# A change to a kernel

A Trainium2 kernel in raw Bass for eight cores. Each change is traced through the code before it is run; then its result is given, and at the end why.

## The inputs

From the reference program:

~~~python
kernel_name = 'mk_seq_preln_d1_jaxref_r2_bf8abe'
_drawn_inputs = setup_inputs
def setup_inputs(seed: int=0):
    np.random.seed(seed)
    _w = jnp.asarray
    def _L0_attn_setup():
        import jax, jax.numpy as jnp
        import numpy as np
        import math
        B, T, E, H = (4, 1024, 512, 16)
        D = E // H
        rng = jax.random.key(seed)
        k1, k2, k3, k4, k5 = jax.random.split(rng, 5)
        scale_w = 1.0 / math.sqrt(E)
        return {'query': jax.random.normal(k1, (B, T, E), jnp.float32), 'key': jax.random.normal(k2, (B, T, E), jnp.float32), 'value': jax.random.normal(k3, (B, T, E), jnp.float32), 'in_proj_weight': jax.random.normal(k4, (3 * E, E), jnp.float32) * scale_w, 'out_proj_weight': jax.random.normal(k5, (E, E), jnp.float32) * scale_w}
    _L0_attn_in = _L0_attn_setup()
    def _L0_ffn_setup():
        import jax, jax.numpy as jnp
        import numpy as np
        from jax import lax
        T, B, I, M, O = (128, 64, 512, 512, 512)
        def _xavier(key, shape):
            fan_out, fan_in = shape
            limit = float(np.sqrt(6.0 / (fan_in + fan_out)))
            return jax.random.uniform(key, shape, jnp.float32, -limit, limit)
        key = jax.random.key(seed)
        ks = jax.random.split(key, 9)
        x = jax.random.normal(ks[0], (T, B, I), jnp.float32)
        return {'x': x, 'wf': _xavier(ks[1], (M, I)), 'uf': _xavier(ks[2], (M, M)), 'bf': jnp.zeros((M,), jnp.float32), 'wi': _xavier(ks[3], (M, I)), 'ui': _xavier(ks[4], (M, M)), 'bi': jnp.zeros((M,), jnp.float32), 'wc': _xavier(ks[5], (M, I)), 'uc': _xavier(ks[6], (M, M)), 'bc': jnp.zeros((M,), jnp.float32), 'wo': _xavier(ks[7], (O, I)), 'uo': _xavier(ks[8], (O, M)), 'bo': jnp.zeros((O,), jnp.float32), 'in_c': jnp.zeros((M,), jnp.float32)}
    _L0_ffn_in = _L0_ffn_setup()
    _d = {'L0_attn_query': _L0_attn_in['query'], 'L0_attn_key': _L0_attn_in['key'], 'L0_attn_value': _L0_attn_in['value'], 'L0_attn_in_proj_weight': _L0_attn_in['in_proj_weight'], 'L0_attn_out_proj_weight': _L0_attn_in['out_proj_weight'], 'L0_ffn_wf': _L0_ffn_in['wf'], 'L0_ffn_uf': _L0_ffn_in['uf'], 'L0_ffn_bf': _L0_ffn_in['bf'], 'L0_ffn_wi': _L0_ffn_in['wi'], 'L0_ffn_ui': _L0_ffn_in['ui'], 'L0_ffn_bi': _L0_ffn_in['bi'], 'L0_ffn_wc': _L0_ffn_in['wc'], 'L0_ffn_uc': _L0_ffn_in['uc'], 'L0_ffn_bc': _L0_ffn_in['bc'], 'L0_ffn_wo': _L0_ffn_in['wo'], 'L0_ffn_uo': _L0_ffn_in['uo'], 'L0_ffn_bo': _L0_ffn_in['bo'], 'L0_ffn_in_c': _L0_ffn_in['in_c']}
    _x0 = _d['L0_attn_query']
    _d['L0_attn_query'] = jax.random.normal(jax.random.fold_in(jax.random.key(seed), 1), (8, 1024, 512), dtype=_x0.dtype)
    del _x0
    return _d
def setup_inputs(seed=0):
    import zlib
    import numpy as np
    out = dict(_drawn_inputs(seed))
    spreads = {'L0_ffn_bf': (0.0, 0.795),
     'L0_ffn_bi': (0.0, 0.713),
     'L0_ffn_bc': (0.0, 0.1),
     'L0_ffn_bo': (0.0, 0.1),
     'L0_ffn_in_c': (0.0, 0.8)}
    factors = {}
    for name, (base, spread) in spreads.items():
        noise = np.random.default_rng([zlib.crc32(name.encode()), seed]).standard_normal(out[name].shape)
        drawn = base * np.exp(spread * noise) if base else spread * noise
        out[name] = jnp.asarray(drawn.astype(out[name].dtype))
    for name, factor in factors.items():
        out[name] = (out[name] * factor).astype(out[name].dtype)
    return out
~~~

## The kernel

This version passes the check below. Parts that the changes do not touch are left out, as marked.

~~~python
from contextlib import ExitStack
import numpy as np
import concourse.bass as bass
from concourse import mybir
ALU = mybir.AluOpType
ACT = mybir.ActivationFunctionType
AX_X = mybir.AxisListType.X
F32 = mybir.dt.float32
# ... lines 9 to 15 stand in the diff
H, D = 16, 32
NQ = T // CORES
TT = T // P
OWN = NQ // TT
EC = E // P
HG = P // D
# ... lines 22 to 31 left out
W_TOP = 4.0
FF_TOP = 4096.0
# ... lines 34 to 36 left out
LAG = 3
WORK, MAXB, SCB, PVB = 0, 3, 5, 7
WORK_BANKS = MAXB - WORK
FF_ORDER = ("wo", "wf", "wi", "uf", "ui", "wc", "uc", "uo")
FF = len(FF_ORDER)
# ... lines 42 to 50 stand in the diff
        "ln2_turn": (2, 2)}
KEYS_AT = {0: ((0, 0), (0, 1)), 1: ((1, 0),), 2: ((1, 1),)}
VALUES_AT = {3: ((0, 0),), 4: ((0, 1),), 5: ((1, 0),), 6: ((1, 1),)}
STATS_AT, MOMENTS_OUT_AT, MOMENTS_IN_AT, CHUNKS_AT = (-9, -8, -1, 0), 2, 6, (12, 14, 20, 28)
LOAD_FIRST_AT, LOAD_AFTER = (2, 4), 6
CHUNK_STAGES = ((0, "center"), (3, "scale"), (4, "chunk_high"), (5, "remainder"))
THIRD_STATS_AT, THIRD_LATER, THIRD_CHUNKS_AT = (6, 7, 9, 10), 8, (17, 19, 25, 27)
SECOND_AT = {-2: (("center", 0), ("scale", 0), ("center", 1), ("center", 3)),
             -1: (("chunk_high", 0), ("scale", 1), ("remainder", 0), ("center", 2)),
             0: (("chunk_high", 1), ("scale", 2), ("remainder", 1), ("scale", 3)), 1: (("chunk_high", 2), ("remainder", 2)),
             2: (("chunk_high", 3),), 3: (("remainder", 3), ("fill_ones", None))}
ENDING = {(6, 0): (("load_ff", 0),), (4, 0): (("load_ff", 1),), (4, 3): tuple(("load_x2", b) for b in range(B - 2)),
          (3, 4): (("load_ff", 2),), (3, 5): (("output_x", 0),), (2, 0): (("output_x_copy", 0),),
          (2, 2): (("output_x", 1), ("output_x_copy", 1)), (2, 3): (("output_x", 2), ("output_x_copy", 2), ("load_x2", B - 2)),
          (2, 5): (("output_x", 3), ("output_x_copy", 3)), (1, 0): (("output_x", 4), ("output_x_copy", 4)),
          (1, 1): (("output_x", 5), ("output_x_copy", 5)), (1, 2): (("output_x", 6), ("output_x_copy", 6)), (1, 3): (("state_start",),), (1, 4): (("gate_x", 0, 0),),
# ... lines 67 to 69 left out
def normalisation():
    at = {}
    def put(unit, *step):
        at.setdefault(unit, []).append(step)
    for b in range(2, B):
# ... lines 75 to 81 left out
        for e, first in enumerate(chunks):
            put(start + (LOAD_FIRST_AT[e] if e < 2 else chunks[e - 2] + LOAD_AFTER), "load_chunk", b, e)
            for after, stage in CHUNK_STAGES:
                put(start + first + after, stage, b, e)
    return at
def timeline():
    steps = []
    def add(*step):
        steps.append(step)
# ... lines 91 to 93 left out
    def second_batch(at):
        for stage, e in SECOND_AT.get(at, ()):
            add(stage, *(1, e)[:1 if e is None else 2])
    def weights(r):
        add("weight_tops", r)
# ... lines 99 to 101 left out
    def first_tiles(half, *stages):
        for t in range(half * TT // 2, (half + 1) * TT // 2):
            for stage in stages:
                add(stage, t)
# ... lines 106 to 115 left out
    first_tiles(0, "first_turn", "first_copy")
    first_tiles(1, "first_normalise", "first_high")
    keys(0, 0)
    first_tiles(1, "first_low")
    add("keys_low", 0, 0)
# ... lines 121 to 127 stand in the diff
    weights(2)
    add("queries", 0)
    add("weight_tops", 3)
    add("queries_low", 0)
# ... lines 132 to 134 left out
    add("shift_rows", 2)
# ... lines 136 to 140 left out
    for t in range(TT):
# ... lines 142 to 146 left out
        if t == TT - 1:
            add("max_rows", 0)
# ... lines 149 to 166 left out
    for n in range(GROUPS):
        b, g = divmod(n, NG)
        for u in range(UNITS):
# ... lines 170 to 210 left out
            if u == 7 and n + 1 < GROUPS:
                add("max_rows", n + 1)
            if lows:
                add("piece_low", lows.pop(0))
            if tops and u in TOPS_AT and (n, u) not in TOPS_SKIP:
                add("piece_top", tops.pop(0))
                if not tops:
                    add("piece_reduce")
                    scale_at = unit_index(n, u) + SCALE_LATER
            elif not tops and unit_index(n, u) == scale_at:
                add("piece_scale")
            elif splits and not tops and unit_index(n, u) > scale_at and u in SPLITS_AT:
# ... lines 223 to 229 left out
    last_tail = [(stage, B - 1) for stage in TAIL]
# ... lines 231 to 234 left out
    for t in range(B):
# ... lines 236 to 255 left out
        if t == 1:
            add("output_x", B - 1)
            add("output_x_copy", B - 1)
    add("output_c")
    for b in range(B):
        add("output", b)
    return steps
TIMELINE = timeline()
# ... lines 264 to 270 stand in the diff
    return uses
USE = work_uses()
FILLED_BY = list(USE)
def build(nc, a):
    with ExitStack() as ctx:
        ctx.enter_context(nc.allow_non_contiguous_dma(reason="means and scales of 8 tokens a partition"))
        def sb(name, shape, dt):
            return ctx.enter_context(nc.sbuf_tensor(name, shape, dt))
        def sem(name):
            return ctx.enter_context(nc.semaphore(name))
        def slots(name, count=2):
            return [sem(f"{name}{s}") for s in range(count)]
# ... lines 283 to 300 left out
        piece = sb("piece", [P, 2 * E], F32)
        piece_parts = sb("piece_parts", [P, 2, HL, E], F16)
        p32 = sb("p32", [P, 2, HG, NQ], F32)
        mask_q = sb("mask_q", [P, T], BF16)
# ... lines 305 to 310 stand in the diff
        m32 = sb("m32", [P, HG], F32)
        mparts = sb("mparts", [P, HG, D], F16)
        o_raw = sb("o_raw", [P, H, VW], F32)
        l_inv = sb("l_inv", [P, H], F32)
# ... lines 315 to 321 left out
                                                 ("mean2", "diff", "dev", "diff2", "dev_all", "var"))
        token_moments = sb("token_moments", [P, 2, TT], F32)
        power = sb("power", [P, TT], F32)
        stats2 = sb("stats2", [P, 6], F32)
# ... lines 326 to 336 stand in the diff
        bias = sb("bias", [P, GATES, EC], F32)
        gate_bias = sb("gate_bias", [P, GATES, EC], F32)
        c_start = sb("c_start", [P, EC], F32)
        w_in_v = w_in[:, :].rearrange("p (l e f) -> p l e f", l=HL, e=EC)
# ... lines 341 to 364 left out
        zx_slots = [ks[:, slot * HG * T:slot * HG * T + B * E].bitcast(F32).rearrange("p (b e) -> p b e", b=B // 2)
                    for slot in ((GROUPS - 3) % K_SLOTS, (GROUPS - 2) % K_SLOTS)]
# ... lines 367 to 375 left out
        ps = ctx.enter_context(nc.psum_tensor("ps", [P, 8, E], F32))
        made, mask_loaded, masks_made, misc_loaded = sem("made"), sem("mask_loaded"), sem("masks_made"), sem("misc_loaded")
        own = sem("own")
        xs_first_loaded, xt_first_loaded = slots("xs_first_loaded", TT // 2), slots("xt_first_loaded", EC)
        first_normed, first_high, first_low, first_turned = sem("first_normed"), sem("first_high"), slots("first_low"), slots("first_turned")
        xs_loaded, stats_done, var_done = slots("xs_loaded"), sem("stats_done"), sem("var_done")
        moments_done, moments_stored, moments_loaded = sem("moments_done"), sem("moments_stored"), sem("moments_loaded")
# ... lines 383 to 388 stand in the diff
        q_high, q_done, q_stacked = sem("q_high"), sem("q_done"), sem("q_stacked")
        v_high, v_done = sem("v_high"), sem("v_done")
        max_ready, max_read, max_split, max_in = sem("max_ready"), sem("max_read"), sem("max_split"), sem("max_in")
        scores_ready, exp_done, p_done, values_done = sem("scores_ready"), sem("exp_done"), sem("p_done"), sem("values_done")
        heads_copied, heads_normed = sem("heads_copied"), sem("heads_normed")
        parts_high, parts_done, turned_done = sem("parts_high"), sem("parts_done"), sem("turned_done")
# ... lines 395 to 401 stand in the diff
        x2_loaded, x1_loaded = slots("x2_loaded", B), sem("x1_loaded")
        bo_loaded = sem("bo_loaded")
        z_ready, gates_done, c_done, zx_done = sem("z_ready"), sem("gates_done"), sem("c_done"), sem("zx_done")
        state_done, pre_done, h_done = sem("state_done"), sem("pre_done"), sem("h_done")
        out_done, out_stored = slots("out_done"), sem("out_stored")
        def bank_of(use):
            return WORK + use % WORK_BANKS
        def work(use):
            return ps[:, bank_of(use), :]
# ... lines 411 to 420 left out
        def turned_tile(t):
            return work(USE["first_turn", t]).bitcast(F16).rearrange("p (l e t) -> p l e t", l=HL, e=EC)
        def run(stages):
            for stage, *at in TIMELINE:
                if stage in stages:
                    stages[stage](*at)
# ... lines 427 to 430 left out
        def _(sp):
# ... lines 432 to 531 left out
            def ln2_turn(b):
                sp.wait_ge(turned_done, 2 * b + 2)
                sp.dma_start(x2_dram[b], turned[:, :, :, :].rearrange("p l e q -> p (l e q)")).then_inc(x2_stored, 16)
            def load_ff(part):
# ... lines 536 to 540 left out
                if part == 0:
                    sp.wait_ge(scaled, chunk_index(B, 0))
                    load("wo", w_out2, w_out_loaded)
                    sp.wait_ge(work_ready, USE["keys", (B - 1) * NG - 1, 1] + 1)
                    sp.wait_ge(work_ready, USE["values_in", B - 2, TT - 1] + 1)
                    load("wf", w_gates[0], w_gates_loaded[0])
                    load("wi", w_gates[1], w_gates_loaded[1])
                    sp.wait_ge(work_ready, USE["queries", B - 1] + 1)
                    load("uf", u_gates[0], u_gates_loaded[0])
                if part == 1:
                    sp.wait_ge(work_ready, USE["values_in", B - 1, TT - 1] + 1)
                    load("ui", u_gates[1], u_gates_loaded[1])
                if part == 2:
                    sp.wait_ge(work_ready, USE["keys", GROUPS - 1, 1] + 1)
# ... lines 555 to 567 left out
            def output(b):
                sp.wait_ge(out_done[b % 2], b // 2 + 1)
                sp.dma_start(a["out"][b], x1_all[:, b]).then_inc(out_stored, 16)
            run({"first_loads": first_loads, "first_low": first_low_, "weight_low": weight_low,
# ... lines 572 to 575 left out
                 "ln2_turn": ln2_turn, "load_ff": load_ff, "load_x2": load_x2, "output": output})
            sp.wait_ge(out_stored, 16 * B)
        @block.tensor
        def _(pe):
            def take(use):
                if use < WORK_BANKS:
                    return
                stage, *at = FILLED_BY[use - WORK_BANKS]
                if stage == "first_turn":
                    pe.wait_ge(first_turned[at[0] % 2], at[0] // 2 + 1)
                if stage == "keys":
                    pe.wait_ge(k_done, 2 * at[0] + at[1] + 1)
                if stage == "queries":
                    pe.wait_ge(q_done, at[0] + 1)
                if stage == "values_in":
                    pe.wait_ge(v_done, at[0] * TT + at[1] + 1)
                if stage == "max_rows":
                    pe.wait_ge(max_in, at[0] + 1)
                if stage == "heads_turn":
                    pe.wait_ge(turned_done, 2 * at[0] + 1)
                if stage == "project_out":
                    pe.wait_ge(x1_done, at[0] + 1)
                if stage == "ln2_turn":
# ... lines 599 to 604 stand in the diff
                        last = nc.tensor.matmul(out, lhs(x, e), rhs(y, e),
                                                start=start and e == 0 and k == 0,
                                                stop=stop and e == EC - 1 and k == len(PASSES) - 1,
                                                skip_group_check=True)
                return last
            def turn_parts(use, part):
                bank = work(use).bitcast(F16)
                for l in range(HL):
                    for e in range(EC):
                        at = (l * EC + e) * P
                        last = nc.tensor.transpose(bank[:, at:at + P], part(l, e), ident16[:, :])
                last.then_inc(work_ready, 1)
# ... lines 617 to 622 left out
            def first_turn(t):
                use = USE["first_turn", t]
                take(use)
                pe.wait_ge(made, MADE_FIRST)
                pe.wait_ge(first_low[t % 2], t // 2 + 1)
                turn_parts(use, lambda l, e: first_parts[:, t, l, e * P:(e + 1) * P])
            def queries(b):
                use = USE["queries", b]
                take(use)
                pe.wait_ge(w_done, 2)
                xn_until(b, EC - 1)
                for m in range(NG):
                    last = three_pass(work(use)[:, m * NQ:(m + 1) * NQ].rearrange("p (t q) -> p t q", t=TT),
# ... lines 636 to 638 left out
                last.then_inc(work_ready, 1)
            def keys(n, half, part):
                b, m = divmod(n, NG)
                use = USE["keys", n, half]
                if part == 0:
                    take(use)
                    pe.wait_ge(w_done, 1)
                xn_until(b, 2 * part + 1, (half + 1) * TT // 2)
                last = three_pass(work(use), lambda l, e: w_in_v[:, l, e, E + m * P:E + (m + 1) * P],
                                  lambda l, e: xn_v[:, b % 2, l, e, half * HALF:(half + 1) * HALF],
                                  part == 0, part == 1, range(2 * part, 2 * part + 2))
                if part == 1:
                    last.then_inc(work_ready, 1)
            def values_in(b, t, part):
                use = USE["values_in", b, t]
                if part == 0:
                    take(use)
                    pe.wait_ge(w_done, 3)
                xn_until(b, 2 * part + 1)
                last = three_pass(work(use), lambda l, e: xn_v[:, b % 2, l, e, t * P:(t + 1) * P],
                                  lambda l, e: w_in_v[:, l, e, 2 * E:3 * E],
                                  part == 0, part == 1, range(2 * part, 2 * part + 2))
                if part == 1:
                    last.then_inc(work_ready, 1)
# ... lines 663 to 674 left out
            def max_rows(n):
                use = USE["max_rows", n]
                take(use)
                if n == 0:
                    pe.wait_ge(made, MADE_FIRST)
                pe.wait_ge(max_split, n + 1)
                for h in range(HG):
                    last = nc.tensor.matmul(work(use)[3 * D:P, h * NQ:(h + 1) * NQ], mparts[:, h, :], ident16[:, :],
                                            start=h == 0, stop=h == HG - 1, tile_position=(0, 3 * D),
                                            skip_group_check=True)
                last.then_inc(work_ready, 1)
            def scores(n, u):
# ... lines 687 to 692 left out
                if n < K_SLOTS and u == 0:
                    pe.wait_ge(made, MADE_SHIFTS[n])
# ... lines 695 to 700 left out
                nc.tensor.matmul(bank[:, :, 0:OWN], identb[:, :], mask_t[:, :, :], start=False, stop=True,
                                 skip_group_check=True).then_inc(scores_ready, 1)
            def values(n, u):
                b, g = divmod(n, NG)
                pe.wait_ge(p_done, unit_index(n, u) + 1)
                if u == 0 and n in (0, NG):
                    pe.wait_ge(made, MADE_ALL if n else MADE_ONES)
# ... lines 708 to 712 left out
                for h in range(HG):
                    for l in range(HL):
                        last = nc.tensor.matmul(bank[:, h], pt_v[:, u, l, h, :], v_v[:, b % 2, u, g * HG + h, :],
                                                start=(u, h, l) == (0, 0, 0),
                                                stop=(u, h, l) == (UNITS - 1, HG - 1, HL - 1), skip_group_check=True)
                last.then_inc(values_done, 1)
# ... lines 719 to 722 left out
            def heads_turn(b):
                turn(USE["heads_turn", b], 2 * b + 1)
            def ln2_turn(b):
                turn(USE["ln2_turn", b], 2 * b + 2)
            def project_out(b):
                use = USE["project_out", b]
                take(use)
                pe.wait_ge(turned_done, 2 * b + 1)
                pe.wait_ge(w_done, 4)
                three_pass(work(use), lambda l, e: turned[:, l, e, :], lambda l, e: w_o1[:, l, e, :],
                           True, True).then_inc(work_ready, 1)
            def gate_bank(m):
                return ps[:, MAXB + m, :]
# ... lines 736 to 751 left out
            def gate_c(t, m):
                pe.wait_ge(c_done, EC * (t + 1))
                for g in range(GATES):
                    if t == 0 and m == 0:
                        pe.wait_ge(u_gates_loaded[g], 16)
                    last = three_pass(gate_bank(m)[:, g * NQ:(g + 1) * NQ],
                                      lambda l, e: u_gates[g][:, l, e, m * P:(m + 1) * P],
                                      lambda l, e: c_parts[:, t % 2, l, e, :], False, g == GATES - 1)
                last.then_inc(z_ready, 1)
            def output_x(b):
                use = USE["output_x", b]
                take(use)
                pe.wait_ge(w_out_loaded, 16)
                pe.wait_ge(x2_loaded[b], 16)
                three_pass(work(use), lambda l, e: x2[:, b, l, e, :], lambda l, e: w_out2[:, l, e, :],
                           True, True).then_inc(work_ready, 1)
            def output_c():
                use = USE["output_c",]
                take(use)
                pe.wait_ge(u_out_loaded, 16)
                for e in range(EC):
                    pe.wait_ge(c_done, EC * B + e + 1)
                    last = three_pass(work(use), lambda l, e: c_parts[:, B % 2, l, e, :], lambda l, e: u_out2[:, l, e, :],
                                      True, True, (e,))
                last.then_inc(work_ready, 1)
# ... lines 777 to 783 stand in the diff
                act.wait_ge(work_ready, use + 1)
            def weight_split(r):
                act.wait_ge(w_scaled, r + 1)
                for i in range(ROUNDS[r][0], min(ROUNDS[r][1], 4)):
                    if by_gpsimd(i):
                        nc.scalar.activation(w_raw[i], w_raw[i], ACT.Copy, scale=scale[:, i:i + 1]).then_inc(w_in_place, 1)
                        act.wait_ge(w_in_place, i // 3 + 1)
                        nc.scalar.activation(w_parts[i][:, 0], w_raw[i], ACT.Copy).then_inc(w_high, 1)
                    else:
                        nc.scalar.activation(w_parts[i][:, 0], w_raw[i], ACT.Copy, scale=scale[:, i:i + 1]
                                             ).then_inc(w_high, 1)
            def masks():
                act.wait_ge(misc_loaded, 32)
                for g in range(GATES):
                    nc.scalar.activation(gate_bias[:, g], bias[:, g], ACT.Copy, scale=SIGMOID_HALF[g])
# ... lines 799 to 804 left out
            def first_copy(t):
                if t % 2:
                    return
                filled(USE["first_turn", t])
                nc.scalar.activation(xn_v[:, 0, :, :, t * P:(t + 1) * P], turned_tile(t), ACT.Copy).then_inc(first_turned[0], 1)
            def chunk_high(b, e):
                k = chunk_index(b, e)
                act.wait_ge(scaled, k + 1)
                if b >= 2 and e == 0:
                    act.wait_ge(work_ready, USE["keys", (b - 1) * NG - 1, 1] + 1)
                nc.scalar.activation(xn_v[:, b % 2, 0, e], chunk_at(b, e), ACT.Copy).then_inc(xn_high, 1)
            def queries(b):
                filled(USE["queries", b])
                if b:
                    act.wait_ge(q_stacked, 16 * STACK_DMAS * b)
                nc.scalar.activation(qstage[:, 0], work(USE["queries", b]).rearrange("p (m q) -> p m q", m=NG),
                                     ACT.Copy).then_inc(q_high, 1)
            def keys(n, half, part):
                if part == 0:
                    return
                use = USE["keys", n, half]
                filled(use)
                if n and half == 0:
                    act.wait_ge(k_stacked, 16 * STACK_DMAS * n)
                nc.scalar.activation(kstage_v[:, 0, half * HALF:(half + 1) * HALF], work(use), ACT.Copy
                                     ).then_inc(k_high, 1)
            def values_in(b, t, part):
                if part == 0:
                    return
                use = USE["values_in", b, t]
                filled(use)
# ... lines 836 to 841 left out
            def max_rows(n):
# ... lines 843 to 847 left out
            def scores(n, u):
# ... lines 849 to 854 left out
                else:
                    act.wait_ge(made, MADE_ZEROS)
# ... lines 857 to 880 left out
            def turn(use):
                filled(use)
                nc.scalar.activation(turned[:, :, :, :].rearrange("p l e q -> p (l e q)"), work(use).bitcast(F16), ACT.Copy
                                     ).then_inc(turned_done, 1)
            def heads_turn(b):
                if b:
                    act.wait_ge(x2_stored, 16 * b)
                turn(USE["heads_turn", b])
            def ln2_turn(b):
                act.wait_ge(x1_done, b + 1)
                turn(USE["ln2_turn", b])
            def piece_high_part(i):
                k = PIECES + i
                act.wait_ge(ff_scaled, 1)
# ... lines 895 to 898 left out
                nc.scalar.activation(piece_parts[:, i % 2, 0], piece_v[:, k % 2], ACT.Copy,
                                     scale=ff_scale[:, which:which + 1]).then_inc(piece_high, 1)
            def gate_c(t, m):
# ... lines 902 to 905 left out
                for g in range(GATES):
                    last = nc.scalar.activation(gates[:, count % 2, g], ps[:, MAXB + m, g * NQ:(g + 1) * NQ], ACT.Tanh,
                                                bias=gate_bias[:, g, m:m + 1], scale=gate_scale[:, g:g + 1])
                last.then_inc(gates_done, 1)
            def output_x_copy(b):
                use = USE["output_x", b]
                filled(use)
                if b % (B // 2) == 0:
                    act.wait_ge(scores_ready, unit_index(GROUPS - 2 + b // (B // 2), 0))
                nc.scalar.activation(zx[b], work(use), ACT.Copy).then_inc(zx_done, 1)
            def output(b):
# ... lines 917 to 920 left out
            run({"masks": masks, "first_high": first_high_, "first_copy": first_copy,
                 "weight_split": weight_split, "chunk_high": chunk_high, "queries": queries, "keys": keys,
                 "values_in": values_in, "max_rows": max_rows, "scores": scores, "heads_copy": heads_copy,
                 "heads_high": heads_high, "ln2_high": ln2_high, "heads_turn": heads_turn, "ln2_turn": ln2_turn,
                 "piece_high": piece_high_part, "gate_c": gate_c, "output_x_copy": output_x_copy, "output": output})
        @block.gpsimd
        def _(pool):
            def constants():
                nc.gpsimd.memset(power[:, :], -0.5).then_inc(made, 1)
# ... lines 930 to 946 stand in the diff
            def fill_probabilities():
                pool.wait_ge(stats_done, 2 * TT)
                nc.gpsimd.memset(pt[:, :].bitcast(F32), 0.0).then_inc(made, 1)
            def fill_ones(b):
                if b == 0:
                    pool.wait_ge(work_ready, USE["first_turn", TT - 1] + 1)
                else:
# ... lines 954 to 963 stand in the diff
                pool.wait_ge(made, MADE_FIRST)
                nc.gpsimd.tensor_tensor(token_moments[:, 1, some], var[:, some], power[:, some], ALU.pow).then_inc(moments_done, 1)
            def first_low_(t):
                if t % 2:
# ... lines 968 to 977 left out
            def token_moments_(b):
                pool.wait_ge(var_done, b + 2)
                pool.wait_ge(made, MADE_FIRST)
                nc.gpsimd.tensor_tensor(token_moments[:, 1], var[:, :], power[:, :], ALU.pow).then_inc(moments_done, 1)
# ... lines 982 to 1000 left out
                count = unit_index(n, u)
                pool.wait_ge(exp_done, count + 1)
                nc.gpsimd.tensor_tensor(pt_v[:, u, 1, :, u * OWN:NQ], p32[:, count % 2, :, 0:NQ - u * OWN],
                                        pt_v[:, u, 0, :, u * OWN:NQ], ALU.subtract).then_inc(p_done, 1)
# ... lines 1005 to 1013 stand in the diff
                pool.wait_ge(x1_loaded, 16)
                pool.wait_ge(h_done, b + 1)
# ... lines 1016 to 1024 stand in the diff
            def after(instruction):
                instruction.then_inc(own, 1)
                links[0] += 1
                dve.wait_ge(own, links[0])
            def filled(use):
                dve.wait_ge(work_ready, use + 1)
            def power_of_two(out, value, least):
                after(nc.vector.tensor_scalar(out, value, least, None, ALU.max))
                after(nc.vector.tensor_scalar(out.bitcast(U32), out.bitcast(U32), EXPONENT, None, ALU.bitwise_and))
# ... lines 1034 to 1040 left out
            def moments_of(some):
                even, odd = stats[:, some, 1:3], stats[:, some, 4:6]
                after(nc.vector.tensor_tensor(mean2[:, some], even[:, :, 0], odd[:, :, 0], ALU.add))
                after(nc.vector.tensor_tensor(diff[:, some], even[:, :, 0], odd[:, :, 0], ALU.subtract))
                after(nc.vector.tensor_tensor(dev[:, some], even[:, :, 1], odd[:, :, 1], ALU.add))
                after(nc.vector.tensor_scalar(token_moments[:, 0, some], mean2[:, some], 0.5, None, ALU.mult))
                after(nc.vector.tensor_tensor(diff2[:, some], diff[:, some], diff[:, some], ALU.mult))
                after(nc.vector.scalar_tensor_tensor(dev_all[:, some], diff2[:, some], E / 4.0, dev[:, some], ALU.mult, ALU.add))
                nc.vector.tensor_scalar(var[:, some], dev_all[:, some], 1.0 / E, LN_EPS, ALU.mult, ALU.add).then_inc(var_done, 1)
# ... lines 1050 to 1057 left out
            def first_normalise(t):
                dve.wait_ge(moments_done, t // (TT // 2) + 1)
                nc.vector.tensor_scalar(xs_first[:, t], xs_first[:, t], token_moments[:, 0, t:t + 1], token_moments[:, 1, t:t + 1],
                                        ALU.subtract, ALU.mult).then_inc(first_normed, 1)
# ... lines 1062 to 1066 left out
            def first_copy(t):
                if t % 2:
                    filled(USE["first_turn", t])
                    nc.vector.tensor_copy(xn_v[:, 0, :, :, t * P:(t + 1) * P], turned_tile(t)).then_inc(first_turned[1], 1)
            def weight_tops(r):
                first, last = ROUNDS[r]
                for i in range(first, last):
                    if i < 4:
                        dve.wait_ge(w_loaded[i], 16)
                        source = w_raw[i].rearrange("p e f -> p (e f)")
# ... lines 1077 to 1092 stand in the diff
                if r == 1:
                    after(nc.vector.scalar_tensor_tensor(exp_scale[:, :], inv[:, 0:1], D ** -0.5, inv[:, 1:2],
                                                         ALU.mult, ALU.mult))
                if last == 5:
                    after(nc.vector.tensor_tensor(y_scale[:, :], inv[:, 2:3], inv[:, 3:4], ALU.mult))
            def weight_low(i):
# ... lines 1099 to 1102 left out
                nc.vector.scalar_tensor_tensor(w_parts[i][:, 1], w_raw[i], scale[:, i:i + 1], w_parts[i][:, 0],
                                               ALU.mult, ALU.subtract).then_inc(w_done, 1)
            def center(b, e):
# ... lines 1106 to 1109 left out
                after(nc.vector.tensor_tensor(chunk_at(b, e), chunk_at(b, e), moments_v[:, 0], ALU.subtract))
            def scale_chunk(b, e):
# ... lines 1112 to 1115 left out
                nc.vector.tensor_tensor(chunk_at(b, e), chunk_at(b, e), moments_v[:, 1], ALU.mult).then_inc(scaled, 1)
# ... lines 1117 to 1123 left out
            def queries_low(b):
                dve.wait_ge(q_high, b + 1)
                nc.vector.tensor_tensor(qstage[:, 1], work(USE["queries", b]).rearrange("p (m q) -> p m q", m=NG),
                                        qstage[:, 0], ALU.subtract).then_inc(q_done, 1)
            def keys_low(n, half):
                cols = slice(half * HALF, (half + 1) * HALF)
                dve.wait_ge(k_high, 2 * n + half + 1)
                nc.vector.tensor_tensor(kstage_v[:, 1, cols], work(USE["keys", n, half]), kstage_v[:, 0, cols],
                                        ALU.subtract).then_inc(k_done, 1)
            def values_low(b, t):
                dve.wait_ge(v_high, b * TT + t + 1)
                nc.vector.tensor_tensor(v_v[:, b % 2, t, :, D:2 * D],
                                        work(USE["values_in", b, t]).rearrange("p (h d) -> p h d", h=H),
                                        v_v[:, b % 2, t, :, 0:D], ALU.subtract).then_inc(v_done, 1)
            def max_chunk(n, k):
# ... lines 1139 to 1145 left out
                nc.vector.tensor_tensor_reduce(unmaxed[:, count % 2], ps[:, MAXB + count % 2, :],
                                               mask_q[:, half * HALF:(half + 1) * HALF], 1.0, MASKED, ALU.add, ALU.max,
                                               mx[:, half, h:h + 1]).then_inc(max_read, 1)
            def max_parts(n):
                dve.wait_ge(max_read, (n + 1) * 2 * HG)
                after(nc.vector.tensor_tensor(mxall[:, :], mx[:, 0], mx[:, 1], ALU.max))
                after(nc.vector.tensor_scalar(m32[:, :], mxall[:, :], -1.0 / SHIFT_ROW, None, ALU.mult))
                if n:
                    dve.wait_ge(work_ready, USE["max_rows", n - 1] + 1)
                else:
                    dve.wait_ge(made, MADE_FIRST)
                after(nc.vector.tensor_copy(mparts[:, :, 0], m32[:, :]))
                nc.vector.tensor_tensor(mparts[:, :, 1], m32[:, :], mparts[:, :, 0], ALU.subtract).then_inc(max_split, 1)
            def heads_norm(b):
# ... lines 1160 to 1163 left out
                after(nc.vector.reciprocal(l_inv[:, :], o_raw[:, :, 2 * D]))
                after(nc.vector.tensor_tensor(by_head, o_raw[:, :, 0:D], o_raw[:, :, D:2 * D], ALU.add))
                nc.vector.tensor_tensor(by_head, by_head, l_inv[:, :].unsqueeze(2).broadcast_to([P, H, D]), ALU.mult
# ... lines 1167 to 1174 left out
            def add_own(b):
                use = USE["project_out", b]
                filled(use)
# ... lines 1178 to 1181 left out
                nc.vector.scalar_tensor_tensor(x1[:, :], work(use), y_scale[:, 0:1], x_own[:, :], ALU.mult, ALU.add
                                               ).then_inc(x1_done, 1)
            def ln2_stats(b):
                dve.wait_ge(x1_done, b + 1)
                after(nc.vector.bn_stats(stats2[:, :], x1[:, :]))
                after(nc.vector.bn_aggr(mean_var2[:, :], stats2[:, :]))
                nc.vector.tensor_scalar(var2[:, :], mean_var2[:, 1:2], LN_EPS, None, ALU.add).then_inc(var2_done, 1)
            def ln2_apply(b):
                dve.wait_ge(rstd2_done, b + 1)
                dve.wait_ge(parts_done, 2 * b + 1)
                nc.vector.tensor_scalar(normed[:, :], x1[:, :], mean_var2[:, 0:1], rstd2[:, 0:1], ALU.subtract, ALU.mult
                                        ).then_inc(x2_normed, 1)
            def piece_top(i):
                j, e = divmod(i, EC)
                dve.wait_ge(piece_loaded[i % 2], 16 * (i // 2 + 1))
                at = OF_STATE[:j].count(OF_STATE[j])
                nc.vector.tensor_reduce(piece_tops[:, OF_STATE[j], at, e:e + 1], piece_v[:, i % 2], AX_X, ALU.max,
                                        apply_absolute_value=True).then_inc(piece_topped, 1)
# ... lines 1200 to 1211 stand in the diff
                nc.vector.tensor_tensor(ff_scale[:, 1:2], ff_scale[:, 0:1], inv[:, 4:5], ALU.mult).then_inc(ff_scaled, 1)
                dve.wait_ge(ff_scaled, 1)
            def piece_low(i):
                k = PIECES + i
                which = OF_STATE[i // EC]
                dve.wait_ge(piece_high, i + 1)
                nc.vector.scalar_tensor_tensor(piece_parts[:, i % 2, 1], piece_v[:, k % 2], ff_scale[:, which:which + 1],
                                               piece_parts[:, i % 2, 0], ALU.mult, ALU.subtract).then_inc(piece_done, 1)
            def state_parts(m, slot):
                after(nc.vector.tensor_scalar(c_parts[:, slot, 0, m], c[:, m], scale[:, 4:5], None, ALU.mult))
                nc.vector.scalar_tensor_tensor(c_parts[:, slot, 1, m], c[:, m], scale[:, 4:5], c_parts[:, slot, 0, m],
                                               ALU.mult, ALU.subtract).then_inc(c_done, 1)
            def state_start():
                dve.wait_ge(k_stacked, 16 * STACK_DMAS * GROUPS)
                for m in range(EC):
                    after(nc.vector.tensor_copy(c[:, m], c_start[:, m:m + 1].broadcast_to([P, NQ])))
                    state_parts(m, 0)
            def gate_c(t, m):
# ... lines 1230 to 1232 left out
                after(nc.vector.scalar_tensor_tensor(fc, forget, 1.0, c[:, m], ALU.add, ALU.mult))
                after(nc.vector.scalar_tensor_tensor(ig, take_in, 1.0, cell, ALU.add, ALU.mult))
                after(nc.vector.tensor_tensor(total, fc, ig, ALU.add))
                after(nc.vector.tensor_scalar(c[:, m], total, 0.5, None, ALU.mult))
                state_parts(m, (t + 1) % 2)
            def output_c():
                use = USE["output_c",]
                filled(use)
                dve.wait_ge(bo_loaded, 16)
                nc.vector.scalar_tensor_tensor(state, work(use), ff_inv[:, 0:1], bo_row, ALU.mult, ALU.add
# ... lines 1243 to 1248 left out
            def output(b):
# ... lines 1250 to 1252 left out
                nc.vector.scalar_tensor_tensor(pre[:, b % 2], zx[b], ff_inv[:, 0:1], state, ALU.mult, ALU.add
# ... lines 1254 to 1258 left out
            run({"first_moments": first_moments, "first_normalise": first_normalise, "first_low": first_low_,
                 "first_copy": first_copy, "token_stats": token_stats, "token_moments": token_moments_,
                 "weight_tops": weight_tops, "weight_split": weight_split, "weight_low": weight_low, "center": center,
                 "scale": scale_chunk, "remainder": remainder, "queries_low": queries_low, "keys_low": keys_low,
                 "values_low": values_low,
                 "max_chunk": max_chunk, "max_parts": max_parts, "heads_norm": heads_norm, "heads_low": heads_low,
                 "ln2_low": ln2_low, "add_own": add_own, "ln2_stats": ln2_stats, "ln2_apply": ln2_apply,
                 "piece_top": piece_top, "piece_reduce": piece_reduce, "piece_scale": piece_scale,
                 "piece_low": piece_low, "state_start": state_start, "gate_c": gate_c, "output_c": output_c, "output": output})
# ... lines 1268 to 1293 left out
    for core in range(CORES):
# ... lines 1295 to 1310 left out
~~~

## The check

Each version is built for the chip and then run in the instruction-level simulator with its race detector on. The run must end, and the outputs must be finite and agree with the reference within bounds. A version can fail by a data race, a semaphore race, a deadlock, NaN or inf, wrong values, a read of memory that it has not written, or a refusal by the build. The simulator fills memory that was never written with NaN and refuses most reads of bytes that still belong to an earlier tile.

## Change 1, to the kernel above

~~~diff
--- before.py
+++ after.py
@@ -9,7 +9,6 @@
 F16 = mybir.dt.float16
 BF16 = mybir.dt.bfloat16
 U32 = mybir.dt.uint32
-POOL_MAX = bass.bass_isa.ReduceOp.max
 CORES = 8
 P = 128
 B, T, E = 8, 1024, 512
@@ -42,9 +41,10 @@
 OF_STATE = [int(name[0] == "u") for name in FF_ORDER]
 PIECES = FF * EC
 STACK_DMAS = 3 * HG
-TOPS_AT, TOPS_SKIP, SPLITS_AT, SCALE_LATER = (1, 6, 7), ((1, 1), (2, 1)), (0, 6), 4
+TOPS_AT, TOPS_SKIP, SPLITS_AT, SCALE_LATER = (1, 6, 7), ((1, 1), (2, 1)), (0, 6), 2
 ROUNDS = ((0, 1), (1, 2), (2, 3), (3, 5))
-MADE_FIRST, MADE_SHIFTS, MADE_ONES, MADE_ZEROS, MADE_ALL = 6, (7, 9, 10), 8, 11, 12
+MADE_FIRST, MADE_SHIFTS, MADE_ONES, MADE_ZEROS, MADE_ALL = 8, (10, 11, 13), 12, 14, 15
+SPREAD = 2 * P
 SIGMOID_HALF = (0.5, 0.5, 1.0)
 TAIL = {"heads_norm": (0, 6), "heads_high": (0, 7), "heads_low": (1, 0), "heads_turn": (1, 1), "project_out": (1, 2),
         "add_own": (1, 6), "ln2_stats": (1, 7), "ln2_apply": (2, 0), "ln2_high": (2, 0), "ln2_low": (2, 1),
@@ -121,7 +121,6 @@
     first_tiles(1, "first_turn", "first_copy")
     add("fill_ones", 0)
     weights(1)
-    add("shift_rows", 1)
     keys(0, 1)
     add("keys_low", 0, 1)
     add("weight_low", 1)
@@ -264,7 +263,8 @@
 def work_uses():
     uses = {}
     for stage, *at in TIMELINE:
-        if stage in ("first_turn", "queries", "max_rows", "heads_turn", "project_out", "ln2_turn", "output_x", "output_c") or \
+        if stage in ("first_turn", "queries", "max_rows", "heads_turn", "project_out", "ln2_turn", "output_x", "output_c",
+                     "piece_reduce", "piece_scale") or \
                 stage in ("keys", "values_in") and at[-1] == 1:
             key = (stage, *(at[:-1] if stage in ("keys", "values_in") else at))
             uses[key] = len(uses)
@@ -305,6 +305,8 @@
         mask_t = sb("mask_t", [P, HG, OWN], BF16)
         ident16 = sb("ident16", [P, P], F16)
         identb = sb("identb", [P, P], BF16)
+        ones_row = sb("ones_row", [1, P], BF16)
+        warm = sb("warm", [P, 1], F32)
         unmaxed = sb("unmaxed", [P, 2, HALF], BF16)
         mx = sb("mx", [P, 2, HG], F32)
         mxall = sb("mxall", [P, HG], F32)
@@ -326,11 +328,12 @@
         mean_var2 = sb("mean_var2", [P, 2], F32)
         var2 = sb("var2", [P, 1], F32)
         rstd2 = sb("rstd2", [P, 1], F32)
-        top, all_top, floor, scale, inv = (sb(name, [P, 5], F32) for name in
-                                           ("top", "all_top", "floor", "w_scale", "w_inv"))
+        top, floor, scale, inv = (sb(name, [P, 5], F32) for name in ("top", "floor", "w_scale", "w_inv"))
+        tops16, row_top = sb("tops16", [P, 5], BF16), sb("row_top", [1, 5], BF16)
         exp_scale, y_scale = sb("exp_scale", [P, 1], F32), sb("y_scale", [P, 1], F32)
         piece_tops = sb("piece_tops", [P, 2, FF // 2, EC], F32)
-        ff_top, ff_all, ff_floor = (sb(name, [P, 1], F32) for name in ("ff_top", "ff_all", "ff_floor"))
+        ff_top, ff_floor = (sb(name, [P, 1], F32) for name in ("ff_top", "ff_floor"))
+        ff_top16, ff_row = sb("ff_top16", [P, 1], BF16), sb("ff_row", [1, 1], BF16)
         ff_inv = sb("ff_inv", [P, 1], F32)
         ff_scale = sb("ff_scale", [P, 2], F32)
         gate_scale = sb("gate_scale", [P, GATES], F32)
@@ -383,6 +386,7 @@
         xt_loaded, centered, scaled = slots("xt_loaded"), sem("centered"), sem("scaled")
         xn_high, xn_done = sem("xn_high"), sem("xn_done")
         w_loaded, w_top, w_all, w_scaled = slots("w_loaded", 4), sem("w_top"), sem("w_all"), sem("w_scaled")
+        w_turned, w_row = sem("w_turned"), sem("w_row")
         w_in_place, w_high, w_done = sem("w_in_place"), sem("w_high"), sem("w_done")
         work_ready = sem("work_ready")
         k_high, k_done, k_stacked = sem("k_high"), sem("k_done"), sem("k_stacked")
@@ -395,7 +399,7 @@
         own_loaded, x1_done, x1_stored = sem("own_loaded"), sem("x1_done"), sem("x1_stored")
         var2_done, rstd2_done, x2_normed, x2_stored = sem("var2_done"), sem("rstd2_done"), sem("x2_normed"), sem("x2_stored")
         piece_loaded, piece_topped = slots("piece_loaded"), sem("piece_topped")
-        ff_topped, ff_reduced, ff_scaled = sem("ff_topped"), sem("ff_reduced"), sem("ff_scaled")
+        ff_topped, ff_rowed, ff_scaled = sem("ff_topped"), sem("ff_rowed"), sem("ff_scaled")
         piece_high, piece_done, piece_stored = sem("piece_high"), sem("piece_done"), slots("piece_stored")
         w_gates_loaded, u_gates_loaded = slots("w_gates_loaded", GATES), slots("u_gates_loaded", GATES)
         w_out_loaded, u_out_loaded = sem("w_out_loaded"), sem("u_out_loaded")
@@ -599,6 +603,31 @@
                     pe.wait_ge(turned_done, 2 * at[0] + 2)
                 if stage == "output_x":
                     pe.wait_ge(zx_done, at[0] + 1)
+                if stage == "piece_reduce":
+                    pe.wait_ge(ff_rowed, 1)
+                if stage == "piece_scale":
+                    pe.wait_ge(ff_scaled, 1)
+            def weight_tops(r):
+                first, last = ROUNDS[r]
+                pe.wait_ge(made, MADE_FIRST)
+                pe.wait_ge(w_top, r + 1)
+                for i in range(first, last):
+                    turned_top = nc.tensor.matmul(ps[0:1, PVB, (i - first) * P:(i - first + 1) * P], tops16[:, i:i + 1], identb[:, :],
+                                                  start=i == first, stop=i == last - 1, skip_group_check=True)
+                turned_top.then_inc(w_turned, 1)
+                pe.wait_ge(w_row, r + 1)
+                nc.tensor.matmul(ps[:, PVB, SPREAD + first:SPREAD + last], ones_row[:, :], row_top[:, first:last],
+                                 start=True, stop=True, skip_group_check=True).then_inc(w_all, 1)
+            def piece_reduce():
+                use = USE["piece_reduce",]
+                take(use)
+                pe.wait_ge(ff_topped, 1)
+                nc.tensor.matmul(work(use)[0:1, 0:P], ff_top16[:, :], identb[:, :], start=True, stop=True).then_inc(work_ready, 1)
+            def piece_scale():
+                use = USE["piece_scale",]
+                take(use)
+                pe.wait_ge(ff_rowed, 1)
+                nc.tensor.matmul(work(use)[:, 0:1], ones_row[:, :], ff_row[:, :], start=True, stop=True).then_inc(work_ready, 1)
             def three_pass(out, lhs, rhs, start, stop, chunks=range(EC)):
                 for e in chunks:
                     for k, (x, y) in enumerate(PASSES):
@@ -777,7 +806,8 @@
             run({"first_turn": first_turn, "queries": queries, "keys": keys, "values_in": values_in, "max_chunk": max_chunk,
                  "max_rows": max_rows, "scores": scores, "values": values, "heads_turn": heads_turn,
                  "ln2_turn": ln2_turn, "project_out": project_out, "gate_x": gate_x, "gate_c": gate_c,
-                 "output_x": output_x, "output_c": output_c})
+                 "output_x": output_x, "output_c": output_c, "weight_tops": weight_tops, "piece_reduce": piece_reduce,
+                 "piece_scale": piece_scale})
         @block.scalar
         def _(act):
             def filled(use):
@@ -930,17 +960,18 @@
                 nc.gpsimd.memset(ident16[:, :], 0.0).then_inc(made, 1)
                 nc.gpsimd.memset(identb[:, :], 0.0).then_inc(made, 1)
                 nc.gpsimd.memset(mparts[:, :, :], 0.0).then_inc(made, 1)
-                pool.wait_ge(made, 4)
+                nc.gpsimd.memset(ones_row[:, :], 1.0).then_inc(made, 1)
+                nc.gpsimd.memset(warm[:, :], 1.0).then_inc(made, 1)
+                pool.wait_ge(made, 6)
                 for tile in (ident16, identb):
                     nc.gpsimd.affine_select(out=tile[:, :], in_=tile[:, :], compare_op=ALU.not_equal, fill=1.0, base=0,
                                             pattern=[[-1, P]], channel_multiplier=1).then_inc(made, 1)
+                nc.gpsimd.tensor_tensor(warm[:, :], warm[:, :], power[:, 0:1], ALU.pow).then_inc(made, 1)
                 shift_rows(0)
+                shift_rows(1)
             def shift_rows(slot):
                 pool.wait_ge(made, MADE_SHIFTS[slot] - 1)
-                if slot == 1:
-                    pool.wait_ge(w_all, 2)
                 if slot == 2:
-                    pool.wait_ge(w_all, len(ROUNDS))
                     pool.wait_ge(w_done, 3)
                 nc.gpsimd.memset(ks_v[3 * D:P, slot], SHIFT_ROW).then_inc(made, 1)
                 pool.wait_ge(made, MADE_SHIFTS[slot])
@@ -954,10 +985,6 @@
                     pool.wait_ge(xn_done, chunk_index(b + 1, 0))
                     pool.wait_ge(w_done, 4)
                 nc.gpsimd.memset(v_v[:, b, :, :, 2 * D:VW], 1.0).then_inc(made, 1)
-            def weight_tops(r):
-                first, last = ROUNDS[r]
-                pool.wait_ge(w_top, last)
-                nc.gpsimd.partition_all_reduce(all_top[:, first:last], top[:, first:last], P, POOL_MAX).then_inc(w_all, 1)
             def first_moments(half):
                 some = slice(half * TT // 2, (half + 1) * TT // 2)
                 pool.wait_ge(var_done, half + 1)
@@ -1005,9 +1032,6 @@
             def ln2_stats(b):
                 pool.wait_ge(var2_done, b + 1)
                 nc.gpsimd.tensor_tensor(rstd2[:, :], var2[:, :], power[:, 0:1], ALU.pow).then_inc(rstd2_done, 1)
-            def piece_reduce():
-                pool.wait_ge(ff_topped, 1)
-                nc.gpsimd.partition_all_reduce(ff_all[:, :], ff_top[:, :], P, POOL_MAX).then_inc(ff_reduced, 1)
             def output(b):
                 if b % 2:
                     return
@@ -1016,9 +1040,9 @@
                 nc.gpsimd.tensor_tensor(x1_all[:, b], x1_all[:, b], h_out[:, b % 2], ALU.add).then_inc(out_done[0], 1)
             run({"constants": constants, "first_moments": first_moments, "first_low": first_low_,
                  "fill_probabilities": fill_probabilities, "fill_ones": fill_ones, "weight_low": weight_low,
-                 "shift_rows": shift_rows, "weight_tops": weight_tops,
+                 "shift_rows": shift_rows,
                  "token_moments": token_moments_, "center": center, "remainder": remainder, "scores": scores,
-                 "ln2_stats": ln2_stats, "piece_reduce": piece_reduce, "output": output})
+                 "ln2_stats": ln2_stats, "output": output})
         @block.vector
         def _(dve):
             links = [0]
@@ -1077,16 +1101,20 @@
                     else:
                         dve.wait_ge(misc_loaded, 32)
                         source = c_start[:, :]
-                    nc.vector.tensor_reduce(top[:, i:i + 1], source, AX_X, ALU.max, apply_absolute_value=True
-                                            ).then_inc(w_top, 1)
+                    after(nc.vector.tensor_reduce(top[:, i:i + 1], source, AX_X, ALU.max, apply_absolute_value=True))
+                    power_of_two(floor[:, i:i + 1], top[:, i:i + 1], 1e-15 if i < 4 else 1.0)
+                nc.vector.tensor_copy(tops16[:, first:last], floor[:, first:last]).then_inc(w_top, 1)
+                dve.wait_ge(w_turned, r + 1)
+                nc.vector.tensor_reduce(row_top[:, first:last], ps[0:1, PVB, 0:(last - first) * P].rearrange("o (i p) -> o i p", p=P),
+                                        AX_X, ALU.max).then_inc(w_row, 1)
             def weight_split(r):
                 dve.wait_ge(w_all, r + 1)
                 first, last = ROUNDS[r]
                 some = slice(first, min(last, 4))
-                power_of_two(floor[:, some], all_top[:, some], 1e-15)
-                after(nc.vector.tensor_scalar(inv[:, some], floor[:, some], 1.0 / W_TOP, None, ALU.mult))
+                spread = ps[:, PVB, SPREAD:SPREAD + 5]
+                after(nc.vector.tensor_scalar(inv[:, some], spread[:, some], 1.0 / W_TOP, None, ALU.mult))
                 if last == 5:
-                    power_of_two(inv[:, 4:5], all_top[:, 4:5], 1.0)
+                    after(nc.vector.tensor_copy(inv[:, 4:5], spread[:, 4:5]))
                     after(nc.vector.reciprocal(scale[:, 4:5], inv[:, 4:5]))
                 nc.vector.reciprocal(scale[:, some], inv[:, some]).then_inc(w_scaled, 1)
                 dve.wait_ge(w_scaled, r + 1)
@@ -1200,12 +1228,16 @@
             def piece_reduce():
                 dve.wait_ge(piece_topped, PIECES)
                 after(nc.vector.tensor_scalar(piece_tops[:, 1], piece_tops[:, 1], inv[:, 4:5], None, ALU.mult))
-                nc.vector.tensor_reduce(ff_top[:, :], piece_tops[:, :, :, :].rearrange("p w j e -> p (w j e)"), AX_X,
-                                        ALU.max).then_inc(ff_topped, 1)
+                after(nc.vector.tensor_reduce(ff_top[:, :], piece_tops[:, :, :, :].rearrange("p w j e -> p (w j e)"), AX_X, ALU.max))
+                power_of_two(ff_floor[:, :], ff_top[:, :], 1e-15)
+                nc.vector.tensor_copy(ff_top16[:, :], ff_floor[:, :]).then_inc(ff_topped, 1)
+                use = USE["piece_reduce",]
+                filled(use)
+                nc.vector.tensor_reduce(ff_row[:, :], work(use)[0:1, 0:P], AX_X, ALU.max).then_inc(ff_rowed, 1)
             def piece_scale():
-                dve.wait_ge(ff_reduced, 1)
-                power_of_two(ff_floor[:, :], ff_all[:, :], 1e-15)
-                after(nc.vector.tensor_scalar(ff_inv[:, :], ff_floor[:, :], 1.0 / FF_TOP, None, ALU.mult))
+                use = USE["piece_scale",]
+                filled(use)
+                after(nc.vector.tensor_scalar(ff_inv[:, :], work(use)[:, 0:1], 1.0 / FF_TOP, None, ALU.mult))
                 for g in range(GATES):
                     after(nc.vector.tensor_scalar(gate_scale[:, g:g + 1], ff_inv[:, :], SIGMOID_HALF[g], None, ALU.mult))
                 after(nc.vector.reciprocal(ff_scale[:, 0:1], ff_inv[:, :]))
~~~

### Trace

1. Hunks in order.
 - `POOL_MAX` goes.
 - `SCALE_LATER` goes 4 to 2, the `MADE_*` constants are renumbered, and `SPREAD` = 256 is new.
 - `add("shift_rows", 1)` leaves the timeline.
 - `work_uses` gains `piece_reduce` and `piece_scale`, so the three work banks rotate differently after them.
 - New SBUF: `ones_row`, `warm`, `tops16`, `row_top`, `ff_top16`, `ff_row`. Removed: `all_top`, `ff_all`.
 - New semaphores `w_turned`, `w_row`, `ff_rowed`; `ff_reduced` goes.
 - PE gains `weight_tops` (bank 7), `piece_reduce` and `piece_scale` (work banks), and two cases in `take`.
 - Pool: two more memsets, a `warm` pow, early `shift_rows(1)`, fewer waits, no all-reduces.
 - DVE: power of two before the cross-partition maximum, row maxima out of PSUM, scales read from PSUM.

2. Count `made`. The memsets power, ident16, identb, mparts, ones_row and warm give 6, and `pool.wait_ge(made, 6)` matches. The two selects give 7 and 8, the pow gives 9. `shift_rows(0)` waits 10-1 = 9 and raises to 10; `shift_rows(1)` waits 10 and raises to 11. `fill_ones(0)` gives 12 = `MADE_ONES`. `shift_rows(2)` waits 12, gives 13. `fill_probabilities` gives 14, `fill_ones(1)` 15. The old constants 7, 8, 9, 10, 11, 12 imply this order with slot 1 after the ones, so all constants agree.

3. Can `MADE_FIRST` = 8 be met by the pow in place of the second select? The Trainium skill's GPSIMD page says an instruction completes when all eight cores are done, and each core takes instructions in order. A core finishing the pow has finished its share of both selects, so the pow's completion cannot come first. The eighth increment is identb's.

4. Is `warm` legal and ordered? It reads `warm` and `power[:, 0:1]`, both F32 on 128 partitions, after made >= 6. The same pow form runs on `rstd2`. Nobody else reads `warm`.

5. `shift_rows(1)` moves ahead of everything else on Pool. It writes `ks_v[3 * D:P, 1]`. Before, it ran after `fill_ones(0)`, which waits for the last `first_turn`, and after `w_all` 2. Does slot 1 share bytes with an early load? The views in lines 341 to 364 are left out. `w_all` 2 would not have protected `w_raw[1]`, whose last readers end with `w_done`; slot 2, which keeps `w_done` 3, looks like the slot over a weight buffer. The old wait fits Pool's own all-reduce rather than shared memory. An overlap with the first tiles cannot be excluded from print and stays a residual risk. `scores(1)` waits `MADE_SHIFTS[1]` = 11, the new number.

6. Bank 7 on PE. Banks: work 0-2, max 3-4, scores 5-6, `PVB` 7. Round 0: DVE forms `floor[:, 0:1]`, copies to `tops16`, w_top = 1. PE writes `ps[0:1, 7, 0:128]`; column j is the sum over p of tops[p]·I[p,j] = tops[j]. w_turned = 1, DVE reduces to `row_top[:, 0:1]`, w_row = 1. PE multiplies K=1 `ones_row` by `row_top` into [128, 1] at column 256, w_all = 1. Round 3 (i = 3, 4): i=3 has start=True, clearing the bits over bank and quadrant; i=4 at columns 128:256 has start False and finds clear bits, so it overwrites whatever round 2 left. The read of 0:256 covers exactly what was written. The spread lands at 259:261 and `spread[:, 4:5]` is 260. Sound.

7. May PE write round r+1 while DVE reads round r's spread? `w_top` r+2 is raised by a DVE instruction. `weight_split(r)` reads the spread under `after(...)`, which waits for completion, so if it precedes `weight_tops(r+1)` in DVE order the write comes later. Its place in `weights(r)` is in lines 99 to 101, unprinted; `weight_low(1)` is printed after `weights(1)` and needs scale 1, consistent with the split being inside.

8. Does the attention use of bank 7 meet a scale read? `values(0,0)` waits `p_done` 1, which follows exp, which follows `max_split` from DVE. DVE's `max_parts(0)` comes after split 3, whose spread reads ended under `after`. Ordered.

9. Values. Truncating to a power of two is monotone, so the maximum of floors equals the floor of the maximum. The lower bounds 1e-15 and 1.0 remain. Powers of two are exact in BF16, and the products with 1 and 0 and sums are exact. `inv[:, 4:5]` is the same floor as before. `ff_inv` likewise.

10. Operand rules. `tops16[:, i:i+1]` and `identb` are both BF16 in SBUF; output is F32 PSUM with 128 columns. DVE takes one PSUM input per instruction and writes BF16 only to SBUF. The BF16 `tensor_reduce` outputs use max, which accumulates no rounding; whether the builder objects to a 16-bit output there is unshown, a small risk. Pool touches no PSUM.

11. Counts of `w_top`: now one per round; PE waits r+1, the removed Pool code waited `last`. No printed waiter uses the old count. `w_all` still reaches r+1 for `weight_split`.

12. Where do the new uses fall? If tops begin at group 0: 3, then 2 and 2 by the skips, then 3 per group. After group 10 there are 7 + 24 = 31, so the last is at (11,1): reduce there, scale at (11,3). The start is unprinted. `TAIL` puts `project_out` at (1,2) and `add_own` at (1,6), which for group 8 would be groups 9 and 10, clear of 11. Splits start at the first u in (0,6) after (11,3), namely (11,6), as with (11,5).

13. Rotation. A keys use is numbered at its part 1 but takes the bank at part 0. With A, B, X = `piece_reduce`, D, D takes A's bank; A's consumer must come before D's part 0. Only B lies between, so this holds where the low stages follow promptly; the unit loop is left out. Numbers rise in PE's order of `work_ready` increments, since both come from `TIMELINE`.

14. Cycle check. DVE raises `ff_topped`, then waits `filled(use)`. PE's `piece_reduce` waits for `ff_topped` and the bank three uses back, whose consumer precedes in the timeline. DVE raises `ff_rowed`. PE's `piece_scale` waits that; DVE reads `work(use)[:, 0:1]` under `after` and later raises `ff_scaled`, which `take` awaits before reuse. `take` also awaits `ff_rowed` after the reduce's read. For the weights, PE waits w_top, DVE w_turned, PE w_row, DVE w_all: alternating, with no loop.

15. Slot 2 loses `w_all` 4 but keeps `w_done` 3 and made 12. Pool's all-reduces, which those waits tracked, are gone. The SBUF growth is a few hundred bytes, and three small tiles leave.

16. Weighing: nothing printed fails. Riskiest is the early memset of `ks` slot 1, whose overlaps are unprinted; next the bank rotation around `piece_reduce`. The riskiest new PSUM access, bank 7, is closed by `pe.wait_ge(w_top, r + 1)` behind the `after` in `weight_split`. The forecast is that the version passes; if not, a data race on slot 1 is likeliest.

Verdict before the run: it passes the check (chance of passing: 75 in 100).

### Result

The version passed the check. It also gave the right result on a Trainium2 chip.

## Why change 1 passed

A near version failed with a data race:

~~~text
RaceCondition: Serialization hazard (Pool instruction with Q7 core 6 writing SBUF partitions 96-111 then Pool instruction with Q7 core 0 writing SBUF partitions 96-111): the earlier instruction is Pool instruction #14 and engine Pool is only synchronized with Pool instructions through #13 when the current instruction issues; two Q7 cores both reading, or both writing, the same 16 SBUF partitions at the same time can corrupt data and hang the Pool engine (seen on trn2 hardware). Make the Pool engine wait for the earlier instruction's completion before it issues the current one.
Earlier instruction:
[cut]
~~~

From that version to this one:

~~~diff
--- before.py
+++ after.py
@@ -44,5 +44,5 @@
 TOPS_AT, TOPS_SKIP, SPLITS_AT, SCALE_LATER = (1, 6, 7), ((1, 1), (2, 1)), (0, 6), 2
 ROUNDS = ((0, 1), (1, 2), (2, 3), (3, 5))
-MADE_FIRST, MADE_SHIFTS, MADE_ONES, MADE_ZEROS, MADE_ALL = 8, (9, 10, 12), 11, 13, 14
+MADE_FIRST, MADE_SHIFTS, MADE_ONES, MADE_ZEROS, MADE_ALL = 8, (10, 11, 13), 12, 14, 15
 SPREAD = 2 * P
 SIGMOID_HALF = (0.5, 0.5, 1.0)
@@ -967,5 +967,5 @@
                     nc.gpsimd.affine_select(out=tile[:, :], in_=tile[:, :], compare_op=ALU.not_equal, fill=1.0, base=0,
                                             pattern=[[-1, P]], channel_multiplier=1).then_inc(made, 1)
-                nc.gpsimd.tensor_tensor(warm[:, :], warm[:, :], power[:, 0:1], ALU.pow)
+                nc.gpsimd.tensor_tensor(warm[:, :], warm[:, :], power[:, 0:1], ALU.pow).then_inc(made, 1)
                 shift_rows(0)
                 shift_rows(1)
~~~

The fragile place is the Pool sequence in `constants`. The new pow writes `warm[:, :]` from partition 0, so core 6 serves partitions 96-111. `shift_rows(0)` then writes `ks_v[3 * D:P, slot]`, which starts at 96, so core 0 serves the same partitions. The tiles differ, so no data dependency asks for a wait. The message gives the rule: Pool must wait for the earlier instruction's completion. The Trainium skill's GPSIMD page adds that consecutive Pool instructions are no barrier between cores.

Here the pow carries `.then_inc(made, 1)`. Six memsets and two selects make 8, and the pow makes 9. `pool.wait_ge(made, MADE_SHIFTS[slot] - 1)` waits for 10 - 1 = 9, so every core has finished the pow before the memset issues.

The near version's pow had no increment and its first shift count was 9. The wait was therefore for 8, which the selects alone meet. Its message matches: core 6, then core 0, both writing 96-111, with Pool synchronized only through the instruction before #14. The pair's names are cut, so #14 is likely the pow. In the kernel before the change, no pow stood between the selects and `shift_rows(0)`, whose wait for 6 covered both selects.

The trace in hindsight. The forecast was right. Step 2 holds the deciding count: the pow gives 9 and `shift_rows(0)` waits for 9. It was checked only as arithmetic. Steps 3 and 4 never compare the start partitions of the pow (0) and the memset (96), so the core hazard that the wait prevents was not seen.

Step 15 is false: "three small tiles leave". Two leave, `all_top` and `ff_all`. Step 12 puts `project_out` and `add_own` in groups 9 and 10, but their `TAIL` entries, (1, 2) and (1, 6), have the same first number, so both fall in the same group. That they stay clear of group 11 does not depend on this.

Steps 5, 7, 12 and 13 lean on left-out lines: the views, the place of the split inside `weights`, the start of the tops, and the unit loop. The pass settles for the simulator that the early memset of slot 1 and the bank rotation race with nothing. It also settles that the build accepts the BF16 `tensor_reduce` outputs. The chip result was right as well.

To carry over. When an instruction is added on Pool in front of one whose operands start at another partition, check that its own completion is counted in the wait between them, even if the two touch different tiles.
